# FFN hidden-activation quantisation moved to GpSimd with an fp32 transpose, down-projection accumulator moved to another PSUM bank, one early projection/query-transpose slot order exchanged

A Trainium2 kernel in raw Bass, reviewed for correctness before it was run.

## The reference

~~~python
import numpy as np
import jax
import jax.numpy as jnp
def _softmax(x, axis=-1):
    return jax.nn.softmax(x, axis=axis)
def _gelu(x):
    return jax.nn.gelu(x, approximate=True)
def _silu(x):
    return jax.nn.silu(x)
def _sigmoid(x):
    return jax.nn.sigmoid(x)
def _layernorm(x, axis=-1, eps=1e-05):
    m = jnp.mean(x, axis=axis, keepdims=True)
    v = jnp.var(x, axis=axis, keepdims=True)
    return (x - m) / jnp.sqrt(v + eps)
def _scatter_add(tgt, idx, src, axis=0):
    return tgt.at[idx].add(src)
def _segment_sum(src, seg, n):
    return jax.ops.segment_sum(src, seg, n)
kernel_name = 'mk_xattn_ffn_d1_seqx_r8_3dfa0d'
def setup_inputs(seed: int=0):
    np.random.seed(seed)
    _w = jnp.asarray
    def _rec_inputs():
        import jax
        import jax.numpy as jnp
        _rk = jax.random.key(seed)
        x = 7.22e-05 + 1 * jax.random.normal(jax.random.fold_in(_rk, 1), (8, 128, 256), jnp.float32)
        _lenS = 128 - jax.random.randint(jax.random.fold_in(_rk, 7), (8,), 0, max(1, 128 // 4) + 1, jnp.int32)
        _lenS2 = 128 - jax.random.randint(jax.random.fold_in(_rk, 8), (8,), 0, max(1, 128 // 4) + 1, jnp.int32)
        _ctx_2048P = jax.random.normal(jax.random.fold_in(_rk, 11), (8, 16, 256), jnp.float32)
        _ctx_2048c = jax.random.dirichlet(jax.random.fold_in(_rk, 511), 0.3 * jnp.ones((16,), jnp.float32), (8, 128))
        _ctx_2048t = jnp.einsum('bsk,bkd->bsd', _ctx_2048c, _ctx_2048P)
        _ctx_2048t = _ctx_2048t * jax.lax.rsqrt(jnp.mean(jnp.square(_ctx_2048t)) + 1e-12) * 0.953939
        ctx_2048 = 4.13588e-05 + 0.999923 * (_ctx_2048t + 0.3 * jax.random.normal(jax.random.fold_in(_rk, 611), (8, 128, 256), jnp.float32))
        _validS = jnp.arange(128)[None, :] < _lenS[:, None]
        _validS2 = jnp.arange(128)[None, :] < _lenS2[:, None]
        _causal = jnp.tril(jnp.ones((128, 128), dtype=bool))
        mask_SxS2_bc0 = jnp.logical_not(jnp.broadcast_to(_validS2[0:1, :], (128, 128)))
        mask_BxS2_bk0 = jnp.logical_not(jnp.broadcast_to(_validS2[:, :], (8, 128)))
        return (x, ctx_2048, mask_SxS2_bc0, mask_BxS2_bk0)
    x, ctx_2048, mask_SxS2_bc0, mask_BxS2_bk0 = _rec_inputs()
    def _L0_xattn_setup():
        import jax, jax.numpy as jnp
        import numpy as np
        B, LQ, LKV = (4, 128, 128)
        HID, H, G = (256, 32, 8)
        HD = HID // H
        HPG = H // G
        key = jax.random.key(seed)
        ks = jax.random.split(key, 10)
        s = 0.02
        inp = {'X': jax.random.normal(ks[0], (B, LQ, HID), jnp.float32), 'encoder_output': jax.random.normal(ks[1], (B, LKV, HID), jnp.float32), 'causal_mask': jnp.triu(jnp.ones((LQ, LKV), bool), 1), 'padding_mask': jnp.zeros((B, LKV), bool).at[B // 2:, LKV - LKV // 4:].set(True), 'Wq': jax.random.normal(ks[2], (HID, HID), jnp.float32) * s, 'bq': jnp.zeros((HID,), jnp.float32), 'Wk': jax.random.normal(ks[3], (G * HD, HID), jnp.float32) * s, 'bk': jnp.zeros((G * HD,), jnp.float32), 'Wv': jax.random.normal(ks[4], (G * HD, HID), jnp.float32) * s, 'bv': jnp.zeros((G * HD,), jnp.float32), 'Wo': jax.random.normal(ks[5], (HID, HID), jnp.float32) * s, 'bo': jnp.zeros((HID,), jnp.float32)}
        return inp
    _L0_xattn_all = _L0_xattn_setup()
    _L0_xattn_in = {k: v for k, v in _L0_xattn_all.items() if k in ('Wq', 'bq', 'Wk', 'bk', 'Wv', 'bv', 'Wo', 'bo')}
    del _L0_xattn_all
    def _L0_ffn_setup():
        import jax, jax.numpy as jnp
        import numpy as np
        EPS = 1e-05
        RMS_EPS = 1e-06
        def activation_quant(x, num_bits=8):
            qn = -2 ** (num_bits - 1)
            qp = 2 ** (num_bits - 1) - 1
            xf = x.astype(jnp.float32)
            s = qp / jnp.clip(jnp.max(jnp.abs(xf), axis=-1, keepdims=True), EPS, None)
            return (jnp.clip(jnp.round(xf * s), qn, qp) / s).astype(x.dtype)
        def weight_quant(w):
            wf = w.astype(jnp.float32)
            s = 1.0 / jnp.clip(jnp.mean(jnp.abs(wf)), EPS, None)
            return (jnp.clip(jnp.round(wf * s), -1.0, 1.0) / s).astype(w.dtype)
        def bit_linear(x, w):
            qx = x + jax.lax.stop_gradient(activation_quant(x) - x)
            qw = w + jax.lax.stop_gradient(weight_quant(w) - w)
            return jnp.einsum('bsh,oh->bso', qx, qw)
        def rms_norm(x, weight, eps=RMS_EPS):
            xf = x.astype(jnp.float32)
            var = jnp.mean(xf * xf, axis=-1, keepdims=True)
            return weight * (xf * jax.lax.rsqrt(var + eps)).astype(x.dtype)
        key = jax.random.key(seed)
        k1, k2, k3, k4 = jax.random.split(key, 4)
        B, S, H, I = (2, 256, 256, 1024)
        scale = 1.0 / np.sqrt(H)
        return {'x': jax.random.normal(k1, (B, S, H), dtype=jnp.float32), 'w_gate': jax.random.normal(k2, (I, H), dtype=jnp.float32) * scale, 'w_up': jax.random.normal(k3, (I, H), dtype=jnp.float32) * scale, 'w_down': jax.random.normal(k4, (H, I), dtype=jnp.float32) * (1.0 / np.sqrt(I)), 'ln_weight': jnp.ones((I,), dtype=jnp.float32)}
    _L0_ffn_all = _L0_ffn_setup()
    _L0_ffn_in = {k: v for k, v in _L0_ffn_all.items() if k in ('w_gate', 'w_up', 'w_down', 'ln_weight')}
    del _L0_ffn_all
    return {'x': x, 'ctx_2048': ctx_2048, 'mask_SxS2_bc0': mask_SxS2_bc0, 'mask_BxS2_bk0': mask_BxS2_bk0, 'L0_xattn_Wq': _L0_xattn_in['Wq'], 'L0_xattn_bq': _L0_xattn_in['bq'], 'L0_xattn_Wk': _L0_xattn_in['Wk'], 'L0_xattn_bk': _L0_xattn_in['bk'], 'L0_xattn_Wv': _L0_xattn_in['Wv'], 'L0_xattn_bv': _L0_xattn_in['bv'], 'L0_xattn_Wo': _L0_xattn_in['Wo'], 'L0_xattn_bo': _L0_xattn_in['bo'], 'L0_ffn_w_gate': _L0_ffn_in['w_gate'], 'L0_ffn_w_up': _L0_ffn_in['w_up'], 'L0_ffn_w_down': _L0_ffn_in['w_down'], 'L0_ffn_ln_weight': _L0_ffn_in['ln_weight']}
def reference(x, ctx_2048, mask_SxS2_bc0, mask_BxS2_bk0, L0_xattn_Wq, L0_xattn_bq, L0_xattn_Wk, L0_xattn_bk, L0_xattn_Wv, L0_xattn_bv, L0_xattn_Wo, L0_xattn_bo, L0_ffn_w_gate, L0_ffn_w_up, L0_ffn_w_down, L0_ffn_ln_weight):
    import jax
    import jax.numpy as jnp
    def _L0_xattn_ref(X, encoder_output, causal_mask, padding_mask, Wq, bq, Wk, bk, Wv, bv, Wo, bo):
        import jax, jax.numpy as jnp
        import numpy as np
        B, LQ, LKV = (4, 128, 128)
        HID, H, G = (256, 32, 8)
        HD = HID // H
        HPG = H // G
        b = X.shape[0]
        q = X @ Wq.T + bq
        k = encoder_output @ Wk.T + bk
        v = encoder_output @ Wv.T + bv
        q = q.reshape(b, LQ, G, HPG, HD).transpose(0, 2, 3, 1, 4)
        k = k.reshape(b, LKV, G, HD).transpose(0, 2, 1, 3)
        v = v.reshape(b, LKV, G, HD).transpose(0, 2, 1, 3)
        scores = jnp.einsum('bgrqd,bgkd->bgrqk', q, k) / jnp.sqrt(jnp.float32(HD))
        scores = jnp.where(causal_mask[None, None, None, :, :], -jnp.inf, scores)
        scores = jnp.where(padding_mask[:, None, None, None, :], -jnp.inf, scores)
        w = jax.nn.softmax(scores, axis=-1)
        out = jnp.einsum('bgrqk,bgkd->bgrqd', w, v)
        out = out.reshape(b, H, LQ, HD).transpose(0, 2, 1, 3).reshape(b, LQ, HID)
        return out @ Wo.T + bo
    def _L0_ffn_ref(x, w_gate, w_up, w_down, ln_weight):
        import jax, jax.numpy as jnp
        import numpy as np
        EPS = 1e-05
        RMS_EPS = 1e-06
        def activation_quant(x, num_bits=8):
            qn = -2 ** (num_bits - 1)
            qp = 2 ** (num_bits - 1) - 1
            xf = x.astype(jnp.float32)
            s = qp / jnp.clip(jnp.max(jnp.abs(xf), axis=-1, keepdims=True), EPS, None)
            return (jnp.clip(jnp.round(xf * s), qn, qp) / s).astype(x.dtype)
        def weight_quant(w):
            wf = w.astype(jnp.float32)
            s = 1.0 / jnp.clip(jnp.mean(jnp.abs(wf)), EPS, None)
            return (jnp.clip(jnp.round(wf * s), -1.0, 1.0) / s).astype(w.dtype)
        def bit_linear(x, w):
            qx = x + jax.lax.stop_gradient(activation_quant(x) - x)
            qw = w + jax.lax.stop_gradient(weight_quant(w) - w)
            return jnp.einsum('bsh,oh->bso', qx, qw)
        def rms_norm(x, weight, eps=RMS_EPS):
            xf = x.astype(jnp.float32)
            var = jnp.mean(xf * xf, axis=-1, keepdims=True)
            return weight * (xf * jax.lax.rsqrt(var + eps)).astype(x.dtype)
        h = jax.nn.silu(bit_linear(x, w_gate)) * bit_linear(x, w_up)
        h = rms_norm(h, ln_weight)
        return bit_linear(h, w_down)
    x = x + _L0_xattn_ref(_layernorm(x, axis=-1), ctx_2048, mask_SxS2_bc0, mask_BxS2_bk0, L0_xattn_Wq, L0_xattn_bq, L0_xattn_Wk, L0_xattn_bk, L0_xattn_Wv, L0_xattn_bv, L0_xattn_Wo, L0_xattn_bo)
    x = x + _L0_ffn_ref(_layernorm(x, axis=-1), L0_ffn_w_gate, L0_ffn_w_up, L0_ffn_w_down, L0_ffn_ln_weight)
    return x
_drawn_inputs = setup_inputs
def setup_inputs(seed=0):
    import zlib
    import numpy as np
    out = dict(_drawn_inputs(seed))
    spreads = {'L0_xattn_bq': (0.0, 0.757),
     'L0_xattn_bk': (0.0, 0.8),
     'L0_xattn_bv': (0.0, 0.1),
     'L0_xattn_bo': (0.0, 0.1),
     'L0_ffn_ln_weight': (1.0, 0.2)}
    factors = {'L0_xattn_Wq': 5.245, 'L0_xattn_Wk': 5.151}
    for name, (base, spread) in spreads.items():
        noise = np.random.default_rng([zlib.crc32(name.encode()), seed]).standard_normal(out[name].shape)
        drawn = base * np.exp(spread * noise) if base else spread * noise
        out[name] = jnp.asarray(drawn.astype(out[name].dtype))
    for name, factor in factors.items():
        out[name] = (out[name] * factor).astype(out[name].dtype)
    return out
~~~

## The kernel before

This version passed the check below.

Parts that the change does not touch are left out, as marked.

~~~python
from contextlib import ExitStack
import concourse.bass as bass
from concourse import mybir
ALU = mybir.AluOpType
ACT = mybir.ActivationFunctionType
F32 = mybir.dt.float32
BF16 = mybir.dt.bfloat16
F16 = mybir.dt.float16
U8 = mybir.dt.uint8
AX_X = mybir.AxisListType.X
P = 128
HD = 8
NJ = 4
NHH = 2
NR = 4
Q = 32
BIG = -float(2 ** 100)
MROW = 24
MSCALE = 256.0
ROUND = 12582912.0
LN_EPS, RMS_EPS, QEPS = 1e-5, 1e-6, 1e-5
QP = 127.0
OFF = 3
NBUF = 3
def xattn_ffn(nc, x, ctx_in, causal, padding, wq, bq, wk, bk, wv, bv, wo, bo, wg, wu, wd, lnw, out):
    B, S, H = x.shape
    I = wg.shape[0]
    KB = H // P
    IB = I // P
    HALF = 512
    NC = I // HALF
    NG = NHH * NJ
    PL = NHH * NR
    SC = float(HD) ** -0.5
    assert S == P and NG * NR * HD == H and PL == 8
    with ExitStack() as ctx:
        def sb(name, shape, dt):
            return ctx.enter_context(nc.sbuf_tensor(name, shape, dt))
        def sem(name):
            return ctx.enter_context(nc.semaphore(name))
        ps_max = ctx.enter_context(nc.psum_tensor("ps_max", [P, 2, HALF], F32))
        ps_exp = ctx.enter_context(nc.psum_tensor("ps_exp", [P, 2, HALF], F32))
        ps_pv = ctx.enter_context(nc.psum_tensor("ps_pv", [P, 2, HALF], F32))
        ps_a = ctx.enter_context(nc.psum_tensor("ps_a", [P, HALF], F32))
        ps_b = ctx.enter_context(nc.psum_tensor("ps_b", [P, HALF], F32))
        X = sb("X", [P, B, H], F32)
        C = sb("C", [P, B, H], F32)
# ... lines 48 to 84 left out
        QA = sb("QA", [P, NBUF, PL, P], F16)
        KZ = sb("KZ", [P, NBUF, NHH, NJ, P], F16)
        V = sb("V", [P, B, NG, Q], F32)
# ... lines 88 to 90 left out
        PT = sb("PT", [P, 8, HALF], F32)
        OT = sb("OT", [P, NHH, HALF], F32)
        rden = sb("rden", [P, 2, NR, NJ], F32)
        at = sb("at", [P, 2, H], F32)
        atT = sb("atT", [P, KB, P], F32)
        X1 = sb("X1", [P, B, H], F32)
        bn2 = sb("bn2", [P, B, 6], F32)
        mv2 = sb("mv2", [P, B, 2], F32)
# ... lines 99 to 101 left out
        amx = sb("amx", [P, B], F32)
        sx = sb("sx", [P, B], F32)
        rsx = sb("rsx", [P, B], F32)
        xy = sb("xy", [P, 2, H], F32)
        xq = sb("xq", [P, B, H], BF16)
        wsum = sb("wsum", [P, 3], F32)
        wmean = sb("wmean", [P, 3], F32)
        wscale = sb("wscale", [P, 3], F32)
        junk = sb("junk", [P, IB * H], BF16)
        wg_q = sb("wg_q", [P, IB, H], BF16)
        wu_q = sb("wu_q", [P, IB, H], BF16)
        wd_q = sb("wd_q", [P, KB, I], BF16)
        wgT = sb("wgT", [P, KB, I], BF16)
        wuT = sb("wuT", [P, KB, I], BF16)
        wdT = sb("wdT", [P, IB, H], BF16)
        sg_gate = sb("sg_gate", [P, B], F32)
        su_up = sb("su_up", [P, B], F32)
        su_sq = sb("su_sq", [P, B], F32)
        xqT = sb("xqT", [P, 2, KB, P], BF16)
        sil = sb("sil", [P, 2, HALF], F32)
        hh_, hw, hy = (raw[:, :].rearrange("p (n i) -> p n i", n=2) for raw in (wg_raw, wu_raw, wd_raw))
        hq = sb("hq", [P, 2, I], BF16)
        hqT = sb("hqT", [P, 2, IB, P], BF16)
        ssq = sb("ssq", [P, B], F32)
        hmx = sb("hmx", [P, B], F32)
        sm = sb("sm", [P, B, 8], F32)
        Y = sb("Y", [P, B, H], F32)
        in_x0, in_x, in_c0, in_c = sem("in_x0"), sem("in_x"), sem("in_c0"), sem("in_c")
        in_x1, in_c1, in_wq, in_wkv, in_wo, in_bias, in_mask, in_bo = (sem(n) for n in ("in_x1", "in_c1", "in_wq", "in_wkv", "in_wo", "in_bias", "in_mask", "in_bo"))
        in_ffn = [sem(f"in_ffn{n}") for n in range(3)]
        in_lnw = sem("in_lnw")
        consts = sem("consts")
        bufs = sem("bufs")
        vz, v_ones = sem("vz"), sem("v_ones")
        kz_clear = sem("kz_clear")
        pool_step = sem("pool_step")
        dve_step = sem("dve_step")
        act_step = sem("act_step")
        cmask = sem("cmask")
        w_tr = sem("w_tr")
        w_ev = sem("w_ev")
        mask_ready = sem("mask_ready")
        stats1 = sem("stats1")
# ... lines 145 to 151 left out
        a_full, a_free = sem("a_full"), sem("a_free")
        b_full, b_free = sem("b_full"), sem("b_free")
        k_split, q_split = sem("k_split"), sem("q_split")
        max_full, max_read = sem("max_full"), sem("max_read")
        m_half = sem("m_half")
        m_land = [sem("m_land0"), sem("m_land1")]
        exp_full, exp_done = sem("exp_full"), sem("exp_done")
        pv_full, pv_read = sem("pv_full"), sem("pv_read")
        stats2 = sem("stats2")
        xq_ready = sem("xq_ready")
        abs_done = sem("abs_done")
        wsc_ready = sem("wsc_ready")
        w_quant = sem("w_quant")
        t_full = sem("t_full")
        t_act, t_dve = sem("t_act"), sem("t_dve")
        x_full, x_free = sem("x_full"), sem("x_free")
        g_full, sil_done, u_read = sem("g_full"), sem("sil_done"), sem("u_read")
        h_done = sem("h_done")
        ssq_done = sem("ssq_done")
        sh_ready = sem("sh_ready")
        pw_in, pw_out = sem("pw_in"), sem("pw_out")
        hy_done = sem("hy_done")
        hq_done = sem("hq_done")
        ht_full, ht_free = sem("ht_full"), sem("ht_free")
        o_full, o_free = sem("o_full"), sem("o_free")
        out_done = sem("out_done")
        SLOTS = range(-2, B + 4)
        b_use = {}
        for t in SLOTS:
            for kind, b in (("m", t - 1), ("at", t - 3), ("n0", t - 2), ("o", t - 3), ("n1", t - 2)):
                if 0 <= b < B:
                    b_use[kind, b] = len(b_use)
        A_AT = {(-2, 1): ("xc", 0), (-2, 3): ("proj", 0), (-1, 1): ("kt", 0), (-1, 3): ("qt", 0),
                (0, 0): ("xc", 1), (0, 2): ("proj", 1), (0, 4): ("kt", 1),
                (0, 5): ("xc", 2), (0, 6): ("proj", 2), (0, 7): ("qt", 1)}
        for t in range(1, B):
            A_AT.update({(t, i): (kind, f) for i, kind, f in
                         ((1, "xc", t + 2), (3, "proj", t + 2), (4, "kt", t + 1), (6, "qt", t + 1)) if f < B})
        a_uses = {use: n for n, (_, use) in enumerate(sorted(A_AT.items()))}
        def a_use(kind, f):
            return a_uses[kind, f]
        WP = 1024
        NWP = 3 * IB * H // WP
        def wpart(n, quantised=False):
            k, c = divmod(n, NWP // 3)
            cols = slice(WP * c, WP * c + WP)
            if quantised:
                return (wg_q, wu_q, wd_q)[k][:, :, :].rearrange("p a b -> p (a b)")[:, cols]
            return (wg_raw, wu_raw, wd_raw)[k][:, cols]
        def w_slot(n):
            return WSLOT + (NWP - 1) * n // NWP
        WSLOT = 2
        STEPS = [(t, i) for t in SLOTS for i in range(8)]
        LAST_EXP = (B + 1, OFF + 1)
        HEAD = [s for s in STEPS if s <= LAST_EXP]
        CUTS = [(B + 1, 7), (B + 2, 4), (B + 2, 7), STEPS[-1]]
        PERIODS = range(B + 4)
        def tail(n):
            if n >= len(CUTS):
                return []
            return [s for s in STEPS if (CUTS[n - 1] if n else LAST_EXP) < s <= CUTS[n]]
        ABS_STEP = {(0, 2): 0, (0, 4): 1, (0, 7): 2}
        TR_STEP = {(B - 1, 1): 0, (B - 1, 2): 1, (B - 1, 4): 2, (B - 1, 5): 3, (B, 1): 4, (B, 2): 5}
        a_h = ps_a[:, :].bitcast(F16)
        b_h = ps_b[:, :].bitcast(F16)
        block = ctx.enter_context(nc.Block())
        @block.sync
        def _(sp):
# ... lines 220 to 235 left out
            for b in range(B):
                sp.wait_ge(b_free, b_use["m", b] + 1)
                sp.dma_start(QA[MROW:P:Q, b % NBUF, :, :],
                             mT[:, b % 2, :]).then_inc(m_land[b % 2], 16)
            for n in range(B):
                sp.wait_ge(o_free, n + 1)
                sp.dma_start(out[n, :, :], Y[:, n, :]).then_inc(out_done, 16)
            sp.wait_ge(out_done, 16 * B)
        @block.gpsimd
        def _(pool):
            g = nc.gpsimd
            steps = [0]
            def after(ins):
                steps[0] += 1
                ins.then_inc(pool_step, 1)
                pool.wait_ge(pool_step, steps[0])
            g.memset(id_f[:, :], 0.0).then_inc(pool_step, 1)
            g.memset(id_h[:, :], 0.0).then_inc(pool_step, 1)
            g.memset(id_b[:, :], 0.0).then_inc(pool_step, 1)
            steps[0] = 3
            pool.wait_ge(pool_step, 3)
            for m in (id_f, id_h, id_b):
                g.affine_select(out=m[:, :], in_=m[:, :], compare_op=ALU.not_equal, fill=1.0, base=0,
                                pattern=[[-1, P]], channel_multiplier=1).then_inc(consts, 1)
            g.memset(ones_f[:, :], 1.0).then_inc(consts, 1)
            g.memset(neg_half[:, :], -0.5).then_inc(consts, 1)
            def norm1_scale(b):
                pool.wait_ge(stats1, b + 1)
                if b == 0:
                    pool.wait_ge(consts, 5)
                after(g.tensor_scalar(var1[:, b:b + 1], mv1[:, b, 1:2], LN_EPS, None, ALU.add))
                g.tensor_tensor(rs1[:, b:b + 1], var1[:, b:b + 1], neg_half[:, 0:1], ALU.pow).then_inc(rs1_ready, 1)
            def residual_bias(f):
                if f == 0:
                    pool.wait_ge(in_bo, 16)
                g.tensor_tensor(xb[:, f, :], X[:, f, :], bo_bc[:, :], ALU.add).then_inc(xb_ready, 1)
            def split_k(f):
                pool.wait_ge(a_free, a_use("proj", f) + 1)
                if f >= 2:
                    pool.wait_ge(a_full, a_use("kt", f - 2) + 1)
                dst = k_st[:, f % 2, :, :, :].rearrange("p a j s -> p (a j) s")
                src = kf[:, f % 2, :].rearrange("p (n d) -> p n d", d=HD)
# ... lines 278 to 280 left out
            def split_q(f, h):
                if f >= 2:
                    pool.wait_ge(a_full, a_use("qt", f - 2) + 1)
                dst = q_st[:, f % 2, NR * h:NR * h + NR, :, :]
                src = qf[:, f % 2, P * h:P * h + P].rearrange("p (j r d) -> p r j d", j=NJ, r=NR)
# ... lines 286 to 288 left out
            def half_max(b):
                pool.wait_ge(max_read, 8 * b + 8)
                if b >= 2:
                    pool.wait_ge(b_full, b_use["m", b - 2] + 1)
                g.tensor_scalar(mh[:, b % 2, :], mx[:, b % 2, :, :].rearrange("p j n -> p (j n)"),
                                1.0 / MSCALE, None, ALU.mult).then_inc(m_half, 1)
            def norm2_scale(b):
                pool.wait_ge(stats2, b + 1)
                after(g.tensor_scalar(var2[:, b:b + 1], mv2[:, b, 1:2], LN_EPS, None, ALU.add))
                g.tensor_tensor(rs2[:, b:b + 1], var2[:, b:b + 1], neg_half[:, 0:1], ALU.pow).then_inc(rs2_ready, 1)
            def round_w(n):
                if n == 0:
                    pool.wait_ge(wsc_ready, 1)
                k = n // (NWP // 3)
                g.tensor_scalar(wpart(n), wpart(n), wscale[:, k:k + 1], ROUND, ALU.mult, ALU.add).then_inc(w_round, 1)
            def ternary_w(n):
                pool.wait_ge(w_clip, n + 1)
                g.tensor_scalar(wpart(n, True), wpart(n), 1.0, -ROUND, ALU.mult, ALU.add).then_inc(w_quant, 1)
            def step(t, i):
                f = t + 1
# ... lines 309 to 328 left out
                    g.dma_start(lnw_bc[:, :], lnw.partition_broadcast(P)).then_inc(in_lnw, 16)
                if i == 6 and 0 <= t - 3 < B:
                    norm2_scale(t - 3)
            norm1_scale(0)
            g.memset(q_st[:, :, :, :, :].rearrange("p a b c d -> p (a b c d)").bitcast(F32), 0.0).then_inc(bufs, 1)
            g.memset(k_st[:, :, :, :, :].rearrange("p a b c d -> p (a b c d)").bitcast(F32), 0.0).then_inc(bufs, 1)
            pool.wait_ge(bufs, 2)
            for n in range(2):
                g.memset(k_st[:, n, :, :, MROW:MROW + 1], -MSCALE).then_inc(bufs, 1)
            pool.wait_ge(bufs, 4)
            g.memset(V[:, :, :, :].rearrange("p a b c -> p (a b c)"), 0.0).then_inc(vz, 1)
            pool.wait_ge(vz, 1)
            g.memset(V[:, :, :, HD:HD + 1], 1.0).then_inc(v_ones, 1)
            norm1_scale(1)
            g.dma_start(bo_bc[:, :], bo.partition_broadcast(P)).then_inc(in_bo, 16)
            for t, i in HEAD:
                step(t, i)
            def weigh(n):
                pool.wait_ge(u_read, NC * n + NC)
                if n == 0:
                    pool.wait_ge(in_lnw, 16)
                if n >= 2:
                    pool.wait_ge(hy_done, n - 1)
                g.tensor_tensor(hw[:, n % 2, :], hh_[:, n % 2, :], lnw_bc[:, :], ALU.mult).then_inc(hw_done, 1)
            def power(n):
                pool.wait_ge(pw_in, n + 1)
                g.tensor_tensor(sm[:, n, 1:2], sm[:, n, 0:1], neg_half[:, 0:1], ALU.pow).then_inc(pw_out, 1)
            def integers_h(n):
                pool.wait_ge(hy_done, n + 1)
                if n >= 2:
                    pool.wait_ge(ht_full, n - 1)
                g.tensor_scalar(hq[:, n % 2, :], hy[:, n % 2, :], 1.0, -ROUND, ALU.mult, ALU.add).then_inc(hq_done, 1)
            for n in PERIODS:
                for t, i in tail(n):
                    step(t, i)
                if 0 <= n - 1 < B:
                    power(n - 1)
                if 0 <= n - 2 < B:
                    integers_h(n - 2)
                if n < B:
                    weigh(n)
        @block.scalar
        def _(act):
            a = nc.scalar
            act.dma_start(wq_raw[:, :, :], wq.rearrange("(o p) h -> p o h", p=P)).then_inc(in_wq, 16)
            act.dma_start(wkv_raw[0:P // 2, :], wk).then_inc(in_wkv, 16)
            act.dma_start(wkv_raw[P // 2:P, :], wv).then_inc(in_wkv, 16)
            act.wait_ge(w_tr, 1)
            a.activation(wqT[:, :, :].rearrange("p a b -> p (a b)"), ps_max[:, 0, :], ACT.Copy).then_inc(w_ev, 1)
            def evac_wkv():
                act.wait_ge(w_tr, 2)
                a.activation(wkvT[:, :, :].rearrange("p a b -> p (a b)"), ps_max[:, 1, 0:KB * P], ACT.Copy).then_inc(w_ev, 1)
            def evac_xc(f):
                act.wait_ge(a_full, a_use("xc", f) + 1)
                a.activation(xcT[:, :, :].rearrange("p a b -> p (a b)"), ps_a[:, :], ACT.Copy).then_inc(a_free, 1)
            def evac_q(f):
                act.wait_ge(a_full, a_use("qt", f) + 1)
                if f >= NBUF:
                    act.wait_ge(exp_full, 8 * (f - NBUF) + 8)
                a.activation(QA[:, f % NBUF, :, :].rearrange("p a b -> p (a b)"), a_h, ACT.Copy).then_inc(a_free, 1)
            def exp_bank(e):
                act.wait_ge(exp_full, e + 1)
                if e >= 8:
                    act.wait_ge(pv_full, (e - 8) // 4 + 1)
                a.activation(PT[:, e % 8, :], ps_exp[:, e % 2, :], ACT.Exp, scale=SC).then_inc(exp_done, 1)
            def evac_o(u):
                act.wait_ge(pv_full, u + 1)
                if u >= 2:
                    act.wait_ge(b_full, b_use[("n0", "n1")[u % 2], u // 2 - 1] + 1)
                a.activation(OT[:, u % 2, :], ps_pv[:, u % 2, :], ACT.Copy).then_inc(pv_read, 1)
            def evac_at(b):
                act.wait_ge(b_full, b_use["at", b] + 1)
                a.activation(atT[:, :, :].rearrange("p a b -> p (a b)"), ps_b[:, 0:KB * P], ACT.Copy).then_inc(b_free, 1)
            def evac_m(b):
                act.wait_ge(b_full, b_use["m", b] + 1)
                if b == WSLOT - 1:
                    act.wait_ge(wsc_ready, 1)
                if b >= 2:
                    act.wait_ge(m_land[b % 2], 16 * (b // 2))
                a.activation(mT[:, b % 2, :], b_h[0:NJ * PL, 0:P], ACT.Copy).then_inc(b_free, 1)
            def abs_sum(k):
                act.wait_ge(in_ffn[k], 16)
                if k:
                    act.wait_ge(abs_done, k)
                a.activation(junk[:, :], (wg_raw, wu_raw, wd_raw)[k][:, :], ACT.Abs,
                             accum_out=wsum[:, k:k + 1]).then_inc(abs_done, 1)
            def evac_wT(n):
                act.wait_ge(t_full, 2 * n + 1)
                dst = (wgT[:, 0, :], wuT[:, 0, :], wdT[:, 0:IB // 2, :].rearrange("p a b -> p (a b)"))[n]
                a.activation(dst, ps_a[:, :].bitcast(BF16), ACT.Copy).then_inc(t_act, 1)
            def step(t, i):
                kind, f = A_AT.get((t, i), (None, None))
# ... lines 421 to 430 left out
                if (e - 2) % 4 == 3 and 0 <= u < 2 * B:
                    evac_o(u)
                if kind == "qt":
                    evac_q(f)
                if i == 2 and 0 <= t - 3 < B:
                    evac_at(t - 3)
                if TR_STEP.get((t, i), 1) % 2 == 0:
                    evac_wT(TR_STEP[t, i] // 2)
                if t == -1 and i == 5:
                    act.wait_ge(w_tr, 3)
                    a.activation(woT[:, :, :].rearrange("p a b -> p (a b)"), ps_exp[:, 0, :], ACT.Copy).then_inc(w_ev, 1)
                if (t, i) in ABS_STEP:
                    abs_sum(ABS_STEP[t, i])
            for t, i in HEAD:
                step(t, i)
            def silu(n, c):
                k = NC * n + c
                act.wait_ge(g_full, k + 1)
                if k >= 2:
                    act.wait_ge(u_read, k - 1)
                a.activation(sil[:, k % 2, :], ps_max[:, k % 2, :], ACT.Silu, scale=sg_gate[:, n:n + 1]).then_inc(sil_done, 1)
            def square(n):
                act.wait_ge(u_read, NC * n + NC)
                act.wait_ge(abs_done, 3 + n)
                a.activation(junk[:, 0:I], hh_[:, n % 2, :], ACT.Square, accum_out=ssq[:, n:n + 1]).then_inc(abs_done, 1)
            def round_h(n):
                act.wait_ge(sh_ready, n + 1)
                if n >= 2:
                    act.wait_ge(hq_done, n - 1)
                a.activation(hy[:, n % 2, :], hw[:, n % 2, :], ACT.Copy, scale=sm[:, n, 4:5], bias=ROUND).then_inc(hy_done, 1)
            def evac_h(n):
                act.wait_ge(ht_full, n + 1)
                a.activation(hqT[:, n % 2, :, :].rearrange("p a b -> p (a b)"), ps_pv[:, 0, :].bitcast(BF16),
                             ACT.Copy).then_inc(ht_free, 1)
            for n in PERIODS:
                for t, i in tail(n):
                    step(t, i)
                if n < B:
                    silu(n, 0)
                    silu(n, 1)
                if 0 <= n - 2 < B:
                    round_h(n - 2)
                if n < B:
                    square(n)
                if 0 <= n - 3 < B:
                    evac_h(n - 3)
        @block.vector
        def _(dve):
            v = nc.vector
            steps = [0]
            def after(ins):
                steps[0] += 1
                ins.then_inc(dve_step, 1)
                dve.wait_ge(dve_step, steps[0])
            def stats_x(b):
                after(v.bn_stats(bn1[:, b, :], X[:, b, :]))
                v.bn_aggr(mv1[:, b, :], bn1[:, b, :]).then_inc(stats1, 1)
            def norm1(f):
                dve.wait_ge(rs1_ready, f + 1)
                if f >= 2:
                    dve.wait_ge(a_full, a_use("xc", f - 2) + 1)
                v.tensor_scalar(xn[:, f % 2, :], X[:, f, :], mv1[:, f, 0:1], rs1[:, f:f + 1],
                                ALU.subtract, ALU.mult).then_inc(xn_ready, 1)
            dve.wait_ge(in_x0, 16)
            stats_x(0)
# ... lines 496 to 505 left out
            def query_mask():
                dve.wait_ge(in_mask, 48)
                after(v.tensor_scalar(causal_b[:, :], causal_u8[:, :], BIG, None, ALU.mult))
                v.tensor_scalar(pad_b[:, :], pad_u8[:, :], BIG, None, ALU.mult).then_inc(cmask, 1)
                v.scalar_tensor_tensor(mask_q[:, :, :], padrow_u8[:, :, :], BIG,
                                       causal_b[:, :].unsqueeze(1).to_broadcast([P, B, P]), ALU.mult, ALU.add).then_inc(mask_ready, 1)
            def first_split_q():
                dve.wait_ge(bufs, 4)
                dst = q_st[:, 0, NR:2 * NR, :, :]
                src = qf[:, 0, P:2 * P].rearrange("p (j r d) -> p r j d", j=NJ, r=NR)
                dve.wait_ge(a_free, a_use("proj", 0) + 1)
                after(v.tensor_copy(dst[:, :, :, 0:HD], src))
                v.tensor_copy(dst[:, :, :, HD:2 * HD], dst[:, :, :, 0:HD])
                v.tensor_tensor(dst[:, :, :, 2 * HD:3 * HD], src, dst[:, :, :, 0:HD], ALU.subtract).then_inc(q_split, 1)
            def key_mask():
                dve.wait_ge(w_tr, 4)
                after(v.tensor_copy(mask_t[:, :], ps_exp[:, 1, :].bitcast(BF16)[:, 0:P + B]))
                v.tensor_tensor(mask_k[:, :, :], mask_t[:, 0:P].unsqueeze(1).to_broadcast([P, B, P]),
                                mask_t[:, P:P + B].unsqueeze(2).to_broadcast([P, B, P]), ALU.add).then_inc(mask_ready, 1)
            def max_bank(n):
                b, pl = n // 8, n % 8
# ... lines 527 to 530 left out
            def weight_scales():
                dve.wait_ge(b_full, b_use["m", WSLOT - 1] + 1)
                after(v.tensor_scalar(wmean[:, :], ps_b[:, 256:259], 1.0 / (I * H), QEPS, ALU.mult, ALU.max))
                v.reciprocal(wscale[:, :], wmean[:, :]).then_inc(wsc_ready, 1)
            def normalise(b, h):
                dve.wait_ge(b_full, b_use[("n0", "n1")[h], b] + 1)
                src = ps_b[:, :].rearrange("p (r j c) -> p r j c", r=NR, j=NJ)
                after(v.reciprocal(rden[:, h, :, :], src[:, :, :, HD]))
                v.tensor_tensor(at[:, b % 2, P * h:P * h + P].rearrange("p (j r d) -> p r j d", j=NJ, r=NR),
                                src[:, :, :, 0:HD],
                                rden[:, h, :, :].unsqueeze(3).to_broadcast([P, NR, NJ, HD]), ALU.mult).then_inc(b_free, 1)
            def evac_proj(f):
                dve.wait_ge(a_full, a_use("proj", f) + 1)
                if f >= 2:
                    dve.wait_ge(q_split, 2 * (f - 1))
                    dve.wait_ge(k_split, f - 1)
                v.tensor_tensor(kf[:, f % 2, :], ps_a[:, H:H + P // 2], bkv_bc[:, 0:P // 2], ALU.add)
                v.tensor_tensor(V[:, f, :, 0:HD], ps_a[:, H + P // 2:H + P].rearrange("p (n d) -> p n d", d=HD),
                                bkv_bc[:, P // 2:P].rearrange("p (n d) -> p n d", d=HD), ALU.add)
                v.tensor_tensor(qf[:, f % 2, :], ps_a[:, 0:H], bq_bc[:, :], ALU.add).then_inc(a_free, 1)
            def evac_k(f):
                dve.wait_ge(a_full, a_use("kt", f) + 1)
# ... lines 553 to 559 left out
            def residual(b):
                dve.wait_ge(b_full, b_use["o", b] + 1)
                dve.wait_ge(xb_ready, b + 1)
                v.tensor_tensor(X1[:, b, :], ps_b[:, 0:H], xb[:, b, :], ALU.add).then_inc(b_free, 1)
                dve.wait_ge(b_free, b_use["o", b] + 1)
                after(v.bn_stats(bn2[:, b, :], X1[:, b, :]))
                v.bn_aggr(mv2[:, b, :], bn2[:, b, :]).then_inc(stats2, 1)
            def quant_x(b):
# ... lines 568 to 573 left out
                after(v.tensor_scalar(xy[:, b % 2, :], y, rsx[:, b:b + 1], ROUND, ALU.mult, ALU.add))
                v.tensor_scalar(xq[:, b, :], xy[:, b % 2, :], ROUND, None, ALU.subtract).then_inc(xq_ready, 1)
            def clip_w(n):
                dve.wait_ge(w_round, n + 1)
                v.tensor_scalar(wpart(n), wpart(n), ROUND - 1.0, ROUND + 1.0, ALU.max, ALU.min).then_inc(w_clip, 1)
            def evac_wT(n):
                dve.wait_ge(t_full, 2 * n + 2)
# ... lines 581 to 623 left out
            def scales(b0, b1):
                after(v.tensor_scalar(sg_gate[:, b0:b1], sx[:, b0:b1], wmean[:, 0:1], None, ALU.mult))
                after(v.tensor_scalar(su_up[:, b0:b1], sx[:, b0:b1], wmean[:, 1:2], None, ALU.mult))
                after(v.scalar_tensor_tensor(su_sq[:, b0:b1], su_up[:, b0:b1], 1.0 / I, su_up[:, b0:b1], ALU.mult, ALU.mult))
            def evac_xq(n):
                dve.wait_ge(x_full, n + 1)
                v.tensor_copy(xqT[:, n % 2, :, :].rearrange("p a b -> p (a b)"),
                              ps_a[:, :].bitcast(BF16)[:, 0:KB * P]).then_inc(x_free, 1)
            def gate_up(n, c):
                k = NC * n + c
                dve.wait_ge(sil_done, k + 1)
                if c == 0 and n >= 2:
                    dve.wait_ge(abs_done, 3 + n - 1)
                    dve.wait_ge(hw_done, n - 1)
                v.tensor_tensor(hh_[:, n % 2, HALF * c:HALF * c + HALF], ps_exp[:, k % 2, :], sil[:, k % 2, :],
                                ALU.mult).then_inc(u_read, 1)
            def h_max(n):
                dve.wait_ge(hw_done, n + 1)
                v.tensor_reduce(hmx[:, n:n + 1], hw[:, n % 2, :], AX_X, ALU.max, apply_absolute_value=True).then_inc(h_done, 1)
            def mean_square(n):
                dve.wait_ge(abs_done, 3 + n + 1)
                v.tensor_scalar(sm[:, n, 0:1], ssq[:, n:n + 1], su_sq[:, n:n + 1], RMS_EPS, ALU.mult, ALU.add).then_inc(pw_in, 1)
            def scale_h(n):
                s = lambda k: sm[:, n, k:k + 1]
                dve.wait_ge(pw_out, n + 1)
                v.tensor_scalar(s(2), su_up[:, n:n + 1], s(1), None, ALU.mult).then_inc(h_done, 1)
                dve.wait_ge(h_done, 2 * n + 2)
                after(v.tensor_scalar(s(5), hmx[:, n:n + 1], s(2), QEPS, ALU.mult, ALU.max))
                after(v.reciprocal(s(3), s(5)))
                v.tensor_scalar(s(4), s(3), s(2), QP, ALU.mult, ALU.mult).then_inc(sh_ready, 1)
                after(v.tensor_scalar(s(6), s(5), wmean[:, 2:3], 1.0 / QP, ALU.mult, ALU.mult))
            def result(n):
                dve.wait_ge(o_full, n + 1)
                v.scalar_tensor_tensor(Y[:, n, :], ps_pv[:, 1, 0:H], sm[:, n, 6:7], X1[:, n, :], ALU.mult, ALU.add).then_inc(o_free, 1)
            scales(0, B - 2)
            for n in PERIODS:
                for t, i in tail(n):
                    step(t, i)
                if n == len(CUTS):
                    scales(B - 2, B)
                if n == 0:
                    evac_xq(0)
                if n + 1 < B:
                    evac_xq(n + 1)
                if n < B:
                    gate_up(n, 0)
                    gate_up(n, 1)
                if 0 <= n - 1 < B:
                    mean_square(n - 1)
                    h_max(n - 1)
                    scale_h(n - 1)
                if 0 <= n - 4:
                    result(n - 4)
        @block.tensor
        def _(pe):
            T = nc.tensor
            mm = nc.tensor.matmul
            pe.wait_ge(consts, 5)
            pe.wait_ge(in_wq, 16)
            for o in range(KB):
                for k in range(KB):
                    last = T.transpose(ps_max[:, 0, H * k + P * o:H * k + P * o + P], wq_raw[:, o, P * k:P * k + P], id_f[:, :])
            last.then_inc(w_tr, 1)
            def wkv_T():
                pe.wait_ge(in_wkv, 32)
                for k in range(KB):
                    last = T.transpose(ps_max[:, 1, P * k:P * k + P], wkv_raw[:, P * k:P * k + P], id_f[:, :])
                last.then_inc(w_tr, 1)
            def xc_T(f):
                if f:
                    pe.wait_ge(a_free, a_use("xc", f))
                pe.wait_ge(xn_ready, f + 1)
                if f <= 2:
# ... lines 697 to 702 left out
            def project(f):
                pe.wait_ge(a_free, a_use("proj", f))
                if f == 0:
                    pe.wait_ge(w_ev, 2)
# ... lines 707 to 717 left out
            def q_T(f):
                pe.wait_ge(a_free, a_use("qt", f))
                pe.wait_ge(q_split, 2 * f + 2)
                for n in range(PL):
                    last = T.transpose(a_h[:, P * n:P * n + P], q_st[:, f % 2, n, :, :].rearrange("p j s -> p (j s)"), id_h[:, :])
                last.then_inc(a_full, 1)
            def b_ready(kind, b):
                if b_use[kind, b]:
                    pe.wait_ge(b_free, b_use[kind, b])
            def m_T(b):
                b_ready("m", b)
# ... lines 729 to 750 left out
            def max_scores(n):
                b, pl = n // 8, n % 8
                bf = b % NBUF
                if pl == 0:
                    pe.wait_ge(a_free, a_use("qt", b) + 1)
                if n >= 2:
                    pe.wait_ge(max_read, n - 1)
# ... lines 758 to 782 left out
            def ternary_T(m):
                n, k = divmod(m, 2)
                if m == 0:
                    pe.wait_ge(a_free, len(a_uses))
                elif k == 1:
                    pe.wait_ge(t_act, n + 1)
# ... lines 789 to 801 left out
            def step(t, i):
# ... lines 803 to 837 left out
                if t == -1 and i == 5:
# ... lines 839 to 846 left out
                    T.transpose(tb[:, 0:P], causal_b[:, :], id_b[:, :])
                    T.transpose(tb[:, P:P + B], pad_b[:, :], id_b[0:B, 0:B]).then_inc(w_tr, 1)
                if (t, i) in TR_STEP:
                    ternary_T(TR_STEP[t, i])
            for t, i in HEAD:
                step(t, i)
            def xq_T(n):
# ... lines 854 to 858 left out
                for k in range(KB):
                    last = T.transpose(ps_a[:, :].bitcast(BF16)[:, P * k:P * k + P], xq[:, n, P * k:P * k + P], id_b[:, :])
                last.then_inc(x_full, 1)
            def gate_up(n, c):
                k = NC * n + c
                if c == 0:
                    pe.wait_ge(x_free, n + 1)
                if k >= 2:
                    pe.wait_ge(u_read, k - 1)
                if n == 0:
                    pe.wait_ge(t_act, 3)
                    pe.wait_ge(t_dve, 3)
                    pe.wait_ge(max_read, 8 * B)
                    pe.wait_ge(exp_done, 8 * B)
                cols = slice(HALF * c, HALF * c + HALF)
                for kb in range(KB):
                    mm(ps_max[:, k % 2, :], xqT[:, n % 2, kb, :], wgT[:, kb, cols], start=(kb == 0), stop=(kb == KB - 1))
                for kb in range(KB):
                    last = mm(ps_exp[:, k % 2, :], xqT[:, n % 2, kb, :], wuT[:, kb, cols], start=(kb == 0), stop=(kb == KB - 1))
                last.then_inc(g_full, 1)
            def h_T(n):
                pe.wait_ge(hq_done, n + 1)
                if n:
                    pe.wait_ge(ht_free, n)
                for i in range(IB):
                    last = T.transpose(ps_pv[:, 0, :].bitcast(BF16)[:, P * i:P * i + P], hq[:, n % 2, P * i:P * i + P], id_b[:, :])
                last.then_inc(ht_full, 1)
            def down(n):
                pe.wait_ge(ht_free, n + 1)
                if n:
                    pe.wait_ge(o_free, n)
                for i in range(IB):
                    last = mm(ps_pv[:, 1, 0:H], hqT[:, n % 2, i, :], wdT[:, i, :], start=(i == 0), stop=(i == IB - 1))
                last.then_inc(o_full, 1)
            for n in PERIODS:
                for t, i in tail(n):
                    step(t, i)
                if n == 0:
                    xq_T(0)
                if n + 1 < B:
                    xq_T(n + 1)
                if n < B:
                    gate_up(n, 0)
                    gate_up(n, 1)
                if 0 <= n - 4:
                    down(n - 4)
                if 0 <= n - 3 < B:
                    h_T(n - 3)
_INS = ["x", "ctx_2048", "mask_SxS2_bc0", "mask_BxS2_bk0", "L0_xattn_Wq", "L0_xattn_bq", "L0_xattn_Wk", "L0_xattn_bk",
        "L0_xattn_Wv", "L0_xattn_bv", "L0_xattn_Wo", "L0_xattn_bo", "L0_ffn_w_gate", "L0_ffn_w_up", "L0_ffn_w_down",
        "L0_ffn_ln_weight"]
def kernel(**inputs):
    import numpy as _np
    import concourse.bacc as _bacc
# ... lines 913 to 916 left out
    for name in _INS:
        a = _np.ascontiguousarray(inputs[name])
        arrays[f"in_{name}"] = a
        args.append(nc.dram_tensor(f"in_{name}", a.shape, _mybir.dt.from_np(a.dtype), kind="ExternalInput").ap())
    o = nc.dram_tensor("out_0", inputs["x"].shape, _mybir.dt.float32, kind="ExternalOutput").ap()
# ... lines 922 to 925 left out
~~~

## The change

The hidden activation is scaled and rounded on GpSimd into the magic-number fp32 form. It is transposed in that form through both `ps_pv` banks, and ScalarE subtracts `ROUND` while evacuating to bf16. This removes the `hq` buffer and one full ScalarE pass per batch. The down projection moves to `ps_b`, which attention has finished with by then, and GpSimd also forms the `su_up` times inverse-RMS product. In the warm-up slot the query transpose of batch 1 is issued before the projection of batch 2.

~~~diff
--- before.py
+++ after.py
@@ -119,9 +119,8 @@
         su_sq = sb("su_sq", [P, B], F32)
         xqT = sb("xqT", [P, 2, KB, P], BF16)
         sil = sb("sil", [P, 2, HALF], F32)
         hh_, hw, hy = (raw[:, :].rearrange("p (n i) -> p n i", n=2) for raw in (wg_raw, wu_raw, wd_raw))
-        hq = sb("hq", [P, 2, I], BF16)
         hqT = sb("hqT", [P, 2, IB, P], BF16)
         ssq = sb("ssq", [P, B], F32)
         hmx = sb("hmx", [P, B], F32)
         sm = sb("sm", [P, B, 8], F32)
@@ -170,9 +169,8 @@
         ssq_done = sem("ssq_done")
         sh_ready = sem("sh_ready")
         pw_in, pw_out = sem("pw_in"), sem("pw_out")
         hy_done = sem("hy_done")
-        hq_done = sem("hq_done")
         ht_full, ht_free = sem("ht_full"), sem("ht_free")
         o_full, o_free = sem("o_full"), sem("o_free")
         out_done = sem("out_done")
         SLOTS = range(-2, B + 4)
@@ -182,9 +180,9 @@
                 if 0 <= b < B:
                     b_use[kind, b] = len(b_use)
         A_AT = {(-2, 1): ("xc", 0), (-2, 3): ("proj", 0), (-1, 1): ("kt", 0), (-1, 3): ("qt", 0),
                 (0, 0): ("xc", 1), (0, 2): ("proj", 1), (0, 4): ("kt", 1),
-                (0, 5): ("xc", 2), (0, 6): ("proj", 2), (0, 7): ("qt", 1)}
+                (0, 5): ("xc", 2), (0, 6): ("qt", 1), (0, 7): ("proj", 2)}
         for t in range(1, B):
             A_AT.update({(t, i): (kind, f) for i, kind, f in
                          ((1, "xc", t + 2), (3, "proj", t + 2), (4, "kt", t + 1), (6, "qt", t + 1)) if f < B})
         a_uses = {use: n for n, (_, use) in enumerate(sorted(A_AT.items()))}
@@ -346,26 +344,25 @@
             def weigh(n):
                 pool.wait_ge(u_read, NC * n + NC)
                 if n == 0:
                     pool.wait_ge(in_lnw, 16)
-                if n >= 2:
-                    pool.wait_ge(hy_done, n - 1)
                 g.tensor_tensor(hw[:, n % 2, :], hh_[:, n % 2, :], lnw_bc[:, :], ALU.mult).then_inc(hw_done, 1)
             def power(n):
                 pool.wait_ge(pw_in, n + 1)
-                g.tensor_tensor(sm[:, n, 1:2], sm[:, n, 0:1], neg_half[:, 0:1], ALU.pow).then_inc(pw_out, 1)
-            def integers_h(n):
-                pool.wait_ge(hy_done, n + 1)
+                after(g.tensor_tensor(sm[:, n, 1:2], sm[:, n, 0:1], neg_half[:, 0:1], ALU.pow))
+                g.tensor_tensor(sm[:, n, 2:3], su_up[:, n:n + 1], sm[:, n, 1:2], ALU.mult).then_inc(pw_out, 1)
+            def round_h(n):
+                pool.wait_ge(sh_ready, n + 1)
                 if n >= 2:
                     pool.wait_ge(ht_full, n - 1)
-                g.tensor_scalar(hq[:, n % 2, :], hy[:, n % 2, :], 1.0, -ROUND, ALU.mult, ALU.add).then_inc(hq_done, 1)
+                g.tensor_scalar(hy[:, n % 2, :], hw[:, n % 2, :], sm[:, n, 4:5], ROUND, ALU.mult, ALU.add).then_inc(hy_done, 1)
             for n in PERIODS:
                 for t, i in tail(n):
                     step(t, i)
                 if 0 <= n - 1 < B:
                     power(n - 1)
                 if 0 <= n - 2 < B:
-                    integers_h(n - 2)
+                    round_h(n - 2)
                 if n < B:
                     weigh(n)
         @block.scalar
         def _(act):
@@ -452,25 +449,18 @@
             def square(n):
                 act.wait_ge(u_read, NC * n + NC)
                 act.wait_ge(abs_done, 3 + n)
                 a.activation(junk[:, 0:I], hh_[:, n % 2, :], ACT.Square, accum_out=ssq[:, n:n + 1]).then_inc(abs_done, 1)
-            def round_h(n):
-                act.wait_ge(sh_ready, n + 1)
-                if n >= 2:
-                    act.wait_ge(hq_done, n - 1)
-                a.activation(hy[:, n % 2, :], hw[:, n % 2, :], ACT.Copy, scale=sm[:, n, 4:5], bias=ROUND).then_inc(hy_done, 1)
             def evac_h(n):
                 act.wait_ge(ht_full, n + 1)
-                a.activation(hqT[:, n % 2, :, :].rearrange("p a b -> p (a b)"), ps_pv[:, 0, :].bitcast(BF16),
-                             ACT.Copy).then_inc(ht_free, 1)
+                a.activation(hqT[:, n % 2, :, :].rearrange("p a b -> p (a b)"),
+                             ps_pv[:, :, :].rearrange("p a b -> p (a b)"), ACT.Copy, bias=-ROUND).then_inc(ht_free, 1)
             for n in PERIODS:
                 for t, i in tail(n):
                     step(t, i)
                 if n < B:
                     silu(n, 0)
                     silu(n, 1)
-                if 0 <= n - 2 < B:
-                    round_h(n - 2)
                 if n < B:
                     square(n)
                 if 0 <= n - 3 < B:
                     evac_h(n - 3)
@@ -645,17 +635,16 @@
                 v.tensor_scalar(sm[:, n, 0:1], ssq[:, n:n + 1], su_sq[:, n:n + 1], RMS_EPS, ALU.mult, ALU.add).then_inc(pw_in, 1)
             def scale_h(n):
                 s = lambda k: sm[:, n, k:k + 1]
                 dve.wait_ge(pw_out, n + 1)
-                v.tensor_scalar(s(2), su_up[:, n:n + 1], s(1), None, ALU.mult).then_inc(h_done, 1)
-                dve.wait_ge(h_done, 2 * n + 2)
+                dve.wait_ge(h_done, n + 1)
                 after(v.tensor_scalar(s(5), hmx[:, n:n + 1], s(2), QEPS, ALU.mult, ALU.max))
                 after(v.reciprocal(s(3), s(5)))
                 v.tensor_scalar(s(4), s(3), s(2), QP, ALU.mult, ALU.mult).then_inc(sh_ready, 1)
                 after(v.tensor_scalar(s(6), s(5), wmean[:, 2:3], 1.0 / QP, ALU.mult, ALU.mult))
             def result(n):
                 dve.wait_ge(o_full, n + 1)
-                v.scalar_tensor_tensor(Y[:, n, :], ps_pv[:, 1, 0:H], sm[:, n, 6:7], X1[:, n, :], ALU.mult, ALU.add).then_inc(o_free, 1)
+                v.scalar_tensor_tensor(Y[:, n, :], ps_b[:, 0:H], sm[:, n, 6:7], X1[:, n, :], ALU.mult, ALU.add).then_inc(o_free, 1)
             scales(0, B - 2)
             for n in PERIODS:
                 for t, i in tail(n):
                     step(t, i)
@@ -876,20 +865,23 @@
                 for kb in range(KB):
                     last = mm(ps_exp[:, k % 2, :], xqT[:, n % 2, kb, :], wuT[:, kb, cols], start=(kb == 0), stop=(kb == KB - 1))
                 last.then_inc(g_full, 1)
             def h_T(n):
-                pe.wait_ge(hq_done, n + 1)
+                pe.wait_ge(hy_done, n + 1)
                 if n:
                     pe.wait_ge(ht_free, n)
                 for i in range(IB):
-                    last = T.transpose(ps_pv[:, 0, :].bitcast(BF16)[:, P * i:P * i + P], hq[:, n % 2, P * i:P * i + P], id_b[:, :])
+                    col = P * (i % (IB // 2))
+                    last = T.transpose(ps_pv[:, i // (IB // 2), col:col + P], hy[:, n % 2, P * i:P * i + P], id_f[:, :])
                 last.then_inc(ht_full, 1)
             def down(n):
                 pe.wait_ge(ht_free, n + 1)
                 if n:
                     pe.wait_ge(o_free, n)
+                else:
+                    pe.wait_ge(b_free, len(b_use))
                 for i in range(IB):
-                    last = mm(ps_pv[:, 1, 0:H], hqT[:, n % 2, i, :], wdT[:, i, :], start=(i == 0), stop=(i == IB - 1))
+                    last = mm(ps_b[:, 0:H], hqT[:, n % 2, i, :], wdT[:, i, :], start=(i == 0), stop=(i == IB - 1))
                 last.then_inc(o_full, 1)
             for n in PERIODS:
                 for t, i in tail(n):
                     step(t, i)
~~~

## The check

The check is the build for the chip, then a run in the instruction-level simulator with its race detector on. The run must end, and the outputs must be finite and agree with the reference within bounds. The ways it can end:

A. it passes
B. a data race: two accesses to the same memory (SBUF, PSUM or DRAM) that nothing orders, a PSUM bank conflict among them
C. a semaphore race: a wait that different increments can meet, or an increment or clear that is not ordered with a wait and can change what the wait sees
D. deadlock or hang: instructions wait on each other for ever, whether the build finds the cycle, the simulator stops, or the run times out
E. NaN or inf turns up in an output or on the way
F. wrong values: finite, but they differ from the reference by more than the check allows
G. a read of memory that was never written or still holds another tile's data, or an access out of bounds
H. the build refuses the kernel: no space, an operand or instruction that the hardware rules do not allow, or a check of the builder such as low-precision accumulation
I. the chip stops the program with an error

## The review, before the run

Sizes: B=8, I=1024, IB=8, NC=2, so `b_use` has 40 entries and `PERIODS` is 0..11.

**`hw` reuse on GpSimd (least trusted).** `weigh(n)` lost its `hy_done` wait.
- `hw[:, n % 2, :]` is read by DVE `h_max(n-2)` and by Pool `round_h(n-2)`.
- `round_h(n-2)` runs just before `weigh(n)` in the same period and waits `sh_ready >= n-1`. That increment comes from `scale_h(n-2)`, after `h_done >= n-1`, so the DVE read is closed.
- The Pool read against the Pool write is a same-engine write-after-read with no semaphore. Each Q7 core handles its own 16 partitions in order, so the chip is safe.
- Elsewhere the code self-waits for same-engine read-after-write and write-after-write (`after`, `vz`, `abs_done`). The visible code has no adjacent write-after-read to show how the detector judges one, so some risk remains.

**`hy`.** `round_h(n)` waits `ht_full >= n-1`, meaning `h_T(n-2)` has read the slot. Its first use overwrites `wd_raw`. The chain `t_act`/`t_dve`, `g_full`, `sil_done`, `sh_ready` places that after the weight work. `h_T(n)` waits `hy_done >= n+1`.

**`ps_pv`.** Eight 128-column fp32 blocks fill two 512-column banks exactly.
- `h_T(n)` waits `ht_free >= n`, so `evac_h(n-1)` has finished reading.
- The first `h_T` is in period 3. The last attention use is evacuated by `evac_o(15)`. The `n1` transposes of batch 7 at t=9 consume its `OT`, and PE issues them before period 3.
- One ScalarE read over two banks is allowed on trn2 (the Trainium skill, "Advanced Engine Details and Errata").

**`ps_b`.** `down(0)` waits `b_free >= 40`, and five uses times eight batches each increment once.
- The last is `residual(7)` at t=10, in a DVE tail step before period 4.
- Later trips wait `o_free >= n`, from `result(n-1)`.
- Visible FFN transposes use `ps_a` or `ps_pv`, so nothing seen competes for the bank.

**`hqT`.** `evac_h(n)` follows `h_T(n)`, which PE issues after `down(n-1)`. The slot's previous reader `down(n-2)` is therefore complete.

**Counts.** `h_done` now rises once per batch and `dve.wait_ge(h_done, n + 1)` matches. `pw_out` rises once, on the second Pool op. The pow result passes through `after`. `su_up` was completed by DVE before the `pw_in` increment. No visible line still names `hq_done`.

**Deadlock, FFN.**
- Pool period p needs DVE `mean_square(p-1)` and `gate_up(p)` from period p, `scale_h(p-2)` from period p-1, and PE `h_T(p-4)` from period p-1.
- PE `h_T(p-3)` needs Pool period p-1. `down(p-4)` needs ACT and DVE period p-1.
- DVE `scale_h(p-1)` needs `power(p-1)`, the first FFN helper in Pool period p. There is no cycle.

**Slot exchange.** The order is now xc2, qt1, proj2 (uses 7, 8, 9).
- `a_use` is derived from the sorted table, so the waits follow it.
- `project(2)` waits `a_free >= 9`, which covers `evac_xc(2)`. `xcT` is not rewritten until xc3.
- `q_T(1)` needs `q_split >= 4`. Transposing qt(t+1) at (t,6) is already the steady pattern for t>=1.
- `evac_proj(2)` needs only the batch-0 splits. The omitted Pool step lines are the residual doubt.

**Numerics.** `hw*s4 + ROUND` rounds to an integer near 1.5·2^23. A PE transpose writes the input dtype uncast (the Trainium skill, "PSUM — Partial Sum Buffer"), so all 24 bits should survive. `Copy` with `bias=-ROUND` then gives integers within ±127, exact in bf16. Separate multiply and add roundings replace one fused rounding, which matters only at near-ties. Block order i = 4·bank + col/128 matches `hqT[:, n % 2, i, :]` and `wdT[:, i, :]`.

**Build.** Transpose input, identity and output are all fp32, as for `wq_raw`. An immediate `Copy` bias was already in use. SBUF use falls. All 1024 columns are written before they are read.

Chances: A 79, B 9, C 1, D 4, E 1, F 3, G 1, H 2, I 0.

Forecast: A

## The result

The version failed with a data race.

~~~text
RaceCondition: Single-core race (core 0)
WRITE(wu_raw) without proper synchronization with prior op READ(wu_raw) which is Pool instruction #157, but this WRITE is only synchronized with Pool instructions through #155.
Prior Instruction I-376 :  PL TensorScalarPtr wait:S[sh_ready]>=1 out=[dt.float32@wd_raw_set:[[2048, 128], [1, 1024]]] in=[dt.float32@wu_raw_set:[[2048, 128], [1, 1024]], dt.float32@sm_set+4:[[64, 128], [1, 1]], 12582912] op0=AluOpType.mult reverse0=False op1=AluOpType.add reverse1=False apply_transpose=False is_tensor_scalar_addr=False is_scalar_tensor_tensor=False is_tensor_tensor_scan=False negate_second_output=False  update:S[hy_done]++1
Current Instruction I-378 :  PL TensorTensor wait:S[u_read]>=6 out=[dt.float32@wu_raw_set:[[2048, 128], [1, 1024]]] in=[dt.float32@wg_raw_set:[[2048, 128], [1, 1024]], dt.float32@lnw_bc_set:[[1024, 128], [1, 1024]]] op=AluOpType.mult  update:S[hw_done]++1
~~~

## The repair

A later version passed the same check. Against the failing version:

~~~diff
--- before.py
+++ after.py
@@ -339,18 +339,20 @@
             g.memset(V[:, :, :, HD:HD + 1], 1.0).then_inc(v_ones, 1)
             norm1_scale(1)
             g.dma_start(bo_bc[:, :], bo.partition_broadcast(P)).then_inc(in_bo, 16)
             for t, i in HEAD:
                 step(t, i)
             def weigh(n):
                 pool.wait_ge(u_read, NC * n + NC)
                 if n == 0:
                     pool.wait_ge(in_lnw, 16)
+                if n >= 2:
+                    pool.wait_ge(hy_done, n - 1)
                 g.tensor_tensor(hw[:, n % 2, :], hh_[:, n % 2, :], lnw_bc[:, :], ALU.mult).then_inc(hw_done, 1)
             def power(n):
                 pool.wait_ge(pw_in, n + 1)
                 after(g.tensor_tensor(sm[:, n, 1:2], sm[:, n, 0:1], neg_half[:, 0:1], ALU.pow))
                 g.tensor_tensor(sm[:, n, 2:3], su_up[:, n:n + 1], sm[:, n, 1:2], ALU.mult).then_inc(pw_out, 1)
             def round_h(n):
                 pool.wait_ge(sh_ready, n + 1)
                 if n >= 2:
                     pool.wait_ge(ht_full, n - 1)
~~~

## Why

**The two instructions.** I-376 waits on `S[sh_ready]>=1`, reads `wu_raw`, writes `wd_raw` and takes its scalar from `sm_set+4`. Through the views `hh_, hw, hy` over `(wg_raw, wu_raw, wd_raw)`, that is `round_h(0)`: it waits `sh_ready` for `n + 1`, reads slot 0 of `hw` and uses `sm[:, 0, 4:5]`. I-378 waits on `S[u_read]>=6`. With NC = 1024/512 = 2, `NC * n + NC` is 6 at n = 2, so it is `weigh(2)`, which writes `hw[:, 2 % 2, :]`. That is the slot `round_h(0)` reads.

**The order.** Both run in Pool period 2. `round_h(n - 2)` is issued, then `weigh(n)`. `weigh(0)` and `weigh(1)` fill the two slots first, so this is the first trip that reuses one.

**What the write waits for.** Only `pool.wait_ge(u_read, NC * n + NC)` remains for n = 2. DVE raises `u_read` in `gate_up`. Before `gate_up(2, 1)`, DVE has waited on Pool through `pw_out` for batch 0 and through `hw_done`. Both Pool increments precede `round_h(0)`. `round_h` raises only `hy_done`, and Pool no longer waits on it before `weigh`. The detector therefore finds nothing between the read and the overwrite except issue order on one engine, and it does not count that.

**The number #155.** Period 2 issues `power(1)` just before `round_h(0)`: a pow inside `after(...)`, which Pool waits for, then a multiply that Pool does not wait for. If the detector numbers these in sequence, the pow is #155, the multiply #156 and `round_h(0)` #157. That agrees with "only synchronized with Pool instructions through #155". The numbering itself is not shown.

**How it arose.** Before the change, the reader `round_h` ran on ScalarE and `weigh` waited with `pool.wait_ge(hy_done, n - 1)`. The change moved the reader onto Pool and deleted that wait. The hazard stayed: it went from a pair on two engines to a pair on one.

**The repair.** The only two lines added are `if n >= 2:` and `pool.wait_ge(hy_done, n - 1)` in `weigh`. `hy_done` now counts `round_h` on Pool. `round_h(n - 2)` makes it n − 1, so the wait names exactly the last reader of the slot. It covers n = 2 to 7. It cannot hang by itself, because `round_h(n - 2)` stands before `weigh(n)` in Pool order. It puts a real completion wait between the two accesses, so it is more than an annotation.

The repaired version passed with everything else unchanged. The fp32 transpose through `ps_pv`, `bias=-ROUND`, the move to `ps_b`, the `h_done` count and the exchanged slots had nothing to do with the failure.

**Not settled.** A run without the repair stopped at this first report. Whether n = 3 to 7 would be reported too was not run, though the code gives them the same shape. No simulated value was shown to be wrong.

## On a chip

Probably only the checker objects; this was not run on a chip. The Trainium skill's "GPSIMD Engine Reference" says core k serves the same 16 partitions in every instruction and starts the next only when it has finished its share of the last, and both instructions here walk the same 128 partitions. The stale-data hazard measured there is a read of partitions that a different core wrote, which this pair does not do.

## The review in hindsight

The review found the exact pair, called it the place of least trust, and still gave B only 9 and forecast A. The step it leaned on is: "Each Q7 core handles its own 16 partitions in order, so the chip is safe." That answers for the chip, while the check includes a race detector. The error was the weight given to it: the forecast took as likely, with nothing to show it, that the detector accepts Pool's program order for a write after a read.

The review was right that no adjacent write-after-read in the visible code settled this. But the evidence it listed leaned the other way. `after` waits on the engine's own semaphore, and `act.wait_ge(abs_done, 3 + n)` does so merely to order two ScalarE writes of `junk`. If the detector needs these waits, it has no evident reason to trust queue order for a read followed by a write.

One more question would have sharpened it: which semaphore raised by `round_h(n-2)` does `weigh(n)` acquire, directly or through another engine? The answer is none. `u_read` comes from DVE, whose latest knowledge of Pool ends before `round_h(0)`, and the diff deletes the one wait on `hy_done` in `weigh`.

Its other closures (banks, counts, slot exchange, numerics, deadlock) agree with the repaired version passing.

## What to carry to other kernels

When a reader moves onto the engine of the next writer, keep the wait between them: this detector did not take Pool's issue order as ordering here, even for a write after a read. For each reused slot, name the semaphore increment that shows each of its reads complete and find the wait that takes it in, directly or through another engine, or an explicit drain, before the overwrite. For two conflicting Pool accesses with no wait or explicit drain between them, reasoning that the hardware queue is in order answers a different question from the race check.
